# A change to a kernel

A Trainium2 kernel in raw Bass. Each change is traced through the code before it is run; then its result is given, and at the end why.

## The inputs

The reference program's inputs, by name, type and shape:

~~~text
r_white_indices: int32 [2048, 30]
r_black_indices: int32 [2048, 30]
L0_rec_ft_w: float32 [512, 4476]
L0_rec_w1: float32 [512, 1024]
L0_rec_b1: float32 [512]
L0_rec_w2: float32 [256, 512]
L0_rec_b2: float32 [256]
L0_rec_w3: float32 [128, 256]
L0_rec_b3: float32 [128]
L0_rec_wo: float32 [1, 128]
L0_rec_bo: float32 [1]
~~~

## The kernel

This version passes the check below.

~~~python
import concourse.bass as bass
from concourse import mybir
from contextlib import ExitStack
SIDES = 2
ACTIVE = 30
FEATURES = 4476
HIDDEN = 512
BATCH = 2048
TILE = 128
HIGHS = -(-FEATURES // TILE)
PADDED = HIGHS * TILE
CHUNK = 512
PAIRS = BATCH // CHUNK
ROWS = 4
GATHERED = 128
COUNTED = CHUNK - GATHERED
QUADS = COUNTED // ROWS
ALL_QUADS = SIDES * PAIRS * QUADS
INDEX_PART = (ALL_QUADS - QUADS) // 2
PAIRS_OF_INDICES = ROWS * ACTIVE
GROUP = 4
GROUPS = QUADS // GROUP
COUNTS = HIGHS * ROWS
COUNT_STRIDE = 256
UNIT_TILES = HIDDEN // TILE
SECTIONS = 5
SECTION = HIGHS // SECTIONS
SECTION_COLUMNS = SECTION * TILE
RING = 4
H1 = 512
H2 = 256
H3 = 128
MAX_FLOAT_EXPONENT_PAIR = 254
SCALED_EXPONENT = 14
def nnue_kernel(nc, indices, gather_indices, code_table, unit_matrix, ft_w, feature_rows, w1, w2, w3, biases, bo, out):
    F32, F16, I32 = mybir.dt.float32, mybir.dt.float16, mybir.dt.int32
    ALU, ACT, AX = mybir.AluOpType, mybir.ActivationFunctionType, mybir.AxisListType
    ctx = ExitStack()
    with ctx:
        def sb(name, shape, dt):
            return ctx.enter_context(nc.sbuf_tensor(name, shape, dt))
        def pb(name, shape, dt):
            return ctx.enter_context(nc.psum_tensor(name, shape, dt))
        def sem(name):
            return ctx.enter_context(nc.semaphore(name))
        weights = sb("weights", [TILE, 2, HIGHS, HIDDEN], F16)
        multihot_region = sb("multihot_region", [TILE, (HIGHS * COUNTED * (SIDES - 1) + 2 * 2 * PADDED)], F16)
        multihot = [multihot_region[:, HIGHS * COUNTED * i:HIGHS * COUNTED * (i + 1)]
                    .rearrange("p (k n) -> p k n", n=COUNTED) for i in range(SIDES)]
        mlp_region = sb("mlp_region", [TILE, 8 * H1 + 4 * H2 + 2 * H3], F32)
        hidden_region = sb("hidden_region", [TILE, H1 // TILE + SIDES * UNIT_TILES, CHUNK], F32)
        hidden1 = hidden_region[:, 0:H1 // TILE, :]
        hidden0 = hidden_region[:, H1 // TILE:, :]
        small_region = sb("small_region", [TILE, 2 * 2 * SECTION_COLUMNS], F16)
        high_hot = sb("high_hot", [PAIRS_OF_INDICES, RING, COUNTS, GROUP], F16)
        low_hot = sb("low_hot", [PAIRS_OF_INDICES, RING, TILE, GROUP], F16)
        high = sb("high", [PAIRS_OF_INDICES, ALL_QUADS], F16)
        low = sb("low", [PAIRS_OF_INDICES, ALL_QUADS], F16)
        codes = sb("codes", [PAIRS_OF_INDICES, COUNTS + TILE, GROUP], F16)
        high_codes = codes[:, 0:COUNTS, :]
        low_codes = codes[:, COUNTS:COUNTS + TILE, :]
        identity = sb("identity", [TILE, TILE], F16)
        largest = sb("largest", [TILE, UNIT_TILES], F32)
        power = sb("power", [TILE, UNIT_TILES], I32)
        unscale = sb("unscale", [TILE, UNIT_TILES], F32)
        scale = sb("scale", [TILE, UNIT_TILES], F32)
        bias = sb("bias", [TILE, 8], F32)
        bias_out = sb("bias_out", [1, 1], F32)
        listed = sb("listed", [GATHERED, PAIRS, SIDES, ACTIVE], I32)
        equal = sb("equal", [GATHERED, SIDES, ACTIVE, ACTIVE - 1], F16)
        repeated = sb("repeated", [GATHERED, SIDES, ACTIVE], F32)
        rows_wanted = sb("rows_wanted", [GATHERED, SIDES, ACTIVE], I32)
        sums = [sb(f"sums{side}", [GATHERED, HIDDEN], F32) for side in range(SIDES)]
        unit_matrix32 = sb("unit_matrix32", [TILE, TILE], F32)
        hidden_words = hidden_region[:, :, :].rearrange("p k n -> p (k n)")
        stages = [hidden_words[:, hidden_words.shape[1] - PADDED:]]
        stages += [multihot_region[:, HIGHS * COUNTED + 2 * PADDED * i:HIGHS * COUNTED + 2 * PADDED * (i + 1)]
                   .bitcast(F32) for i in range(2)]
        stages += [mlp_region[:, 0:PADDED]]
        w1_sb = mlp_region[:, 0:8 * H1].rearrange("p (k n) -> p k n", n=H1)
        w2_sb = mlp_region[:, 8 * H1:8 * H1 + 4 * H2].rearrange("p (k n) -> p k n", n=H2)
        w3_sb = mlp_region[:, 8 * H1 + 4 * H2:].rearrange("p (k n) -> p k n", n=H3)
        index = hidden_words[0:PAIRS_OF_INDICES, 0:ALL_QUADS].bitcast(I32)
        high_int = hidden_words[0:PAIRS_OF_INDICES, ALL_QUADS:ALL_QUADS + INDEX_PART].bitcast(I32)
        assert ALL_QUADS + INDEX_PART <= hidden_words.shape[1] - PADDED
        split = small_region[:, :].rearrange("p (s h n) -> p s h n", s=2, h=2)
        hidden2 = small_region[:, 0:2 * 2 * CHUNK].bitcast(F32).rearrange("p (k n) -> p k n", n=CHUNK)
        hidden3 = small_region[:, 4 * CHUNK:6 * CHUNK].bitcast(F32)
        scores = hidden2[0:1, 0, :]
        transform_banks = pb("transform", [TILE, 2, CHUNK], F32)
        transform = transform_banks[:, :, 0:COUNTED]
        counts = pb("counts", [TILE, 2, GROUP, COUNT_STRIDE], F32)
        layer = pb("layer", [TILE, 2, CHUNK], F32)
        turned = [layer[:, i, :].bitcast(F16)[:, 0:SECTION_COLUMNS] for i in range(2)]
        index_loaded = sem("index_loaded")
        codes_loaded = sem("codes_loaded")
        identity_loaded = sem("identity_loaded")
        stage_loaded = [sem(f"stage{m}_loaded") for m in range(UNIT_TILES)]
        mlp_loaded = sem("mlp_loaded")
        bias_loaded = sem("bias_loaded")
        pad_cleared = sem("pad_cleared")
        index_steps = sem("index_steps")
        onehots_ready = sem("onehots_ready")
        counted = sem("counted")
        multihot_ready = sem("multihot_ready")
        scale_steps = sem("scale_steps")
        listed_loaded = sem("listed_loaded")
        equal_cleared = sem("equal_cleared")
        repeat_steps = sem("repeat_steps")
        rows_ready = sem("rows_ready")
        gathered = [sem(f"gathered{side}") for side in range(SIDES)]
        sums_turned = sem("sums_turned")
        sums_clipped = sem("sums_clipped")
        high_split = sem("high_split")
        low_split = sem("low_split")
        high_turned = sem("high_turned")
        low_turned = sem("low_turned")
        high_placed = sem("high_placed")
        low_placed = sem("low_placed")
        transform_done = sem("transform_done")
        transform_read = sem("transform_read")
        hidden0_ready = sem("hidden0_ready")
        layer_done = sem("layer_done")
        layer_read = sem("layer_read")
        stored = sem("stored")
        LAYER_BANKS = H1 // TILE + H2 // TILE + H3 // TILE + 1
        block = ctx.enter_context(nc.Block())
        @block.sync
        def _(sp):
            sp.dma_start(index, indices).then_inc(index_loaded, 16)
            for m in range(UNIT_TILES):
                sp.dma_start(stages[m][:, 0:FEATURES], ft_w[m * TILE:(m + 1) * TILE, :])\
                    .then_inc(stage_loaded[m], 16)
            sp.dma_start(listed[:, :, :, :], gather_indices).then_inc(listed_loaded, 16)
            sp.wait_ge(high_split, UNIT_TILES * SECTIONS)
            sp.wait_ge(low_split, UNIT_TILES * SECTIONS)
            sp.dma_start(w1_sb, w1).then_inc(mlp_loaded, 16)
            sp.dma_start(w2_sb, w2).then_inc(mlp_loaded, 16)
            sp.dma_start(w3_sb, w3).then_inc(mlp_loaded, 16)
            with sp.Fori(0, PAIRS) as pair:
                sp.wait_ge(layer_read, LAYER_BANKS * pair + LAYER_BANKS)
                sp.dma_start(out[0:1, bass.ds(pair * CHUNK, CHUNK)], scores).then_inc(stored, 16)
            sp.wait_ge(stored, 16 * PAIRS)
        @block.gpsimd
        def _(pool):
            for stage in stages:
                nc.gpsimd.memset(stage[:, FEATURES:PADDED], 0.0).then_inc(pad_cleared, 1)
            nc.gpsimd.memset(equal[:, :, :, :], 0.0).then_inc(equal_cleared, 1)
            nc.gpsimd.memset(unit_matrix32[:, :], 0.0).then_inc(equal_cleared, 1)
            pool.wait_ge(equal_cleared, 2)
            nc.gpsimd.affine_select(out=unit_matrix32[:, :], in_=unit_matrix32[:, :], compare_op=ALU.not_equal,
                                    fill=1.0, base=0, pattern=[[-1, TILE]], channel_multiplier=1)\
                .then_inc(equal_cleared, 1)
            with pool.Fori(0, PAIRS) as pair:
                pool.wait_ge(rows_ready, pair + 1)
                for j in range(ACTIVE):
                    for side in range(SIDES):
                        if j:
                            pool.wait_ge(gathered[side], 16 * ACTIVE * pair + 16 * j)
                        pool.nop(nofuse=True)
                        nc.gpsimd.indirect_dma_start(
                            out=sums[side][:, :], out_offset=None, in_=feature_rows,
                            in_offset=bass.IndirectOffsetOnAxis(ap=rows_wanted[:, side, j:j + 1], axis=0),
                            compute_op=ALU.add if j else ALU.bypass).then_inc(gathered[side], 16)
        @block.vector
        def _(dve):
            def split_indices(part, first, size):
                quads = slice(first, first + size)
                to = slice(0, size)
                nc.vector.tensor_scalar(high_int[:, to], index[:, quads], 7, None,
                                        ALU.arith_shift_right).then_inc(index_steps, 1)
                dve.wait_ge(index_steps, 3 * part + 1)
                nc.vector.tensor_copy(high[:, quads], high_int[:, to]).then_inc(index_steps, 1)
                dve.wait_ge(index_steps, 3 * part + 2)
                nc.vector.scalar_tensor_tensor(out=low[:, quads], in0=high[:, quads], scalar=-float(TILE),
                                               in1=index[:, quads], op0=ALU.mult, op1=ALU.add)\
                    .then_inc(index_steps, 1)
                dve.wait_ge(index_steps, 3 * part + 3)
            def compare(group, slot, ring_full=True):
                if ring_full:
                    dve.wait_ge(counted, group - (RING - 1))
                quads = bass.ds(group * GROUP, GROUP)
                nc.vector.tensor_tensor(
                    high_hot[:, slot, :, :], high_codes,
                    high[:, quads].unsqueeze(1).to_broadcast([PAIRS_OF_INDICES, COUNTS, GROUP]), ALU.is_equal)
                nc.vector.tensor_tensor(
                    low_hot[:, slot, :, :], low_codes,
                    low[:, quads].unsqueeze(1).to_broadcast([PAIRS_OF_INDICES, TILE, GROUP]), ALU.is_equal)\
                    .then_inc(onehots_ready, 1)
            def weight_scale(m):
                dve.wait_ge(stage_loaded[m], 16)
                dve.wait_ge(pad_cleared, m + 1)
                column = slice(m, m + 1)
                nc.vector.tensor_reduce(largest[:, column], stages[m][:, :], AX.X, ALU.max,
                                        apply_absolute_value=True).then_inc(scale_steps, 1)
                dve.wait_ge(scale_steps, 4 * m + 1)
                nc.vector.tensor_scalar(power[:, column], largest[:, column].bitcast(I32), 0xFF << 23, None,
                                        ALU.bitwise_and).then_inc(scale_steps, 1)
                dve.wait_ge(scale_steps, 4 * m + 2)
                nc.vector.tensor_scalar(unscale[:, column].bitcast(I32), power[:, column],
                                        float((SCALED_EXPONENT + 1) << 23), float(SCALED_EXPONENT << 23),
                                        ALU.max, ALU.subtract).then_inc(scale_steps, 1)
                dve.wait_ge(scale_steps, 4 * m + 3)
                nc.vector.tensor_scalar(scale[:, column].bitcast(I32), unscale[:, column].bitcast(I32),
                                        -1.0, float(MAX_FLOAT_EXPONENT_PAIR << 23),
                                        ALU.mult, ALU.add).then_inc(scale_steps, 1)
                dve.wait_ge(scale_steps, 4 * m + 4)
            def split_low(n):
                m, s = divmod(n, SECTIONS)
                dve.wait_ge(high_split, n + 1)
                if n >= 2:
                    dve.wait_ge(low_turned, n - 1)
                nc.vector.scalar_tensor_tensor(
                    out=split[:, n % 2, 1, :], in0=stages[m][:, s * SECTION_COLUMNS:(s + 1) * SECTION_COLUMNS],
                    scalar=scale[:, m:m + 1], in1=split[:, n % 2, 0, :],
                    op0=ALU.mult, op1=ALU.subtract).then_inc(low_split, 1)
            def place_low(n):
                m, s = divmod(n, SECTIONS)
                dve.wait_ge(low_turned, n + 1)
                nc.vector.tensor_copy(weights[:, 1, s * SECTION:(s + 1) * SECTION, m * TILE:(m + 1) * TILE],
                                      turned[1].rearrange("p (k n) -> p k n", n=TILE))\
                    .then_inc(low_placed, 1)
            def find_rows(pair):
                for d in range(1, ACTIVE):
                    last = nc.vector.tensor_tensor(
                        equal[:, :, d:ACTIVE, d - 1], listed[:, bass.ds(pair, 1), :, d:ACTIVE].squeeze(1),
                        listed[:, bass.ds(pair, 1), :, 0:ACTIVE - d].squeeze(1), ALU.is_equal)
                last.then_inc(repeat_steps, 1)
                dve.wait_ge(repeat_steps, 2 * pair + 1)
                nc.vector.tensor_reduce(repeated[:, :, :], equal[:, :, :, :], AX.X, ALU.max)\
                    .then_inc(repeat_steps, 1)
                dve.wait_ge(repeat_steps, 2 * pair + 2)
                nc.vector.scalar_tensor_tensor(
                    out=rows_wanted[:, :, :], in0=repeated[:, :, :], scalar=float(FEATURES),
                    in1=listed[:, bass.ds(pair, 1), :, :].squeeze(1), op0=ALU.mult, op1=ALU.max)\
                    .then_inc(rows_ready, 1)
            def clip_sums(pair):
                for side in range(SIDES):
                    dve.wait_ge(sums_turned, SIDES * pair + side + 1)
                    nc.vector.tensor_scalar(
                        hidden0[:, UNIT_TILES * side:UNIT_TILES * (side + 1), COUNTED:CHUNK],
                        layer[:, side, :].rearrange("p (m n) -> p m n", n=GATHERED), 1.0, -1.0,
                        ALU.min, ALU.max).then_inc(sums_clipped, 1)
            def clip(unit_tile, bank, row, m):
                dve.wait_ge(transform_done, unit_tile + 1)
                nc.vector.tensor_scalar(hidden0[:, row, 0:COUNTED], transform[:, bank, :],
                                        unscale[:, bass.ds(m, 1)], 1.0, ALU.mult, ALU.min)\
                    .then_inc(transform_read, 1)
                dve.wait_ge(transform_read, unit_tile + 1)
                nc.vector.tensor_scalar(hidden0[:, row, 0:COUNTED], hidden0[:, row, 0:COUNTED], -1.0, None, ALU.max)\
                    .then_inc(hidden0_ready, 1)
            dve.wait_ge(index_loaded, 16)
            split_indices(0, 0, QUADS)
            dve.wait_ge(codes_loaded, 16)
            for g in range(EARLY_GROUPS):
                compare(g, g % RING, g >= RING)
            weight_scale(0)
            split_low(0)
            for s in range(SECTIONS):
                for g in second_groups(s):
                    compare(g, g % RING)
                if s + 1 < SECTIONS:
                    split_low(s + 1)
                if s > 0:
                    place_low(s - 1)
            for s in range(SECTIONS):
                for g in third_groups(s):
                    compare(g, g % RING)
                if s == HALF_FROM:
                    place_low(SECTIONS - 1)
            weight_scale(1)
            split_low(SECTIONS)
            dve.wait_ge(listed_loaded, 16)
            dve.wait_ge(equal_cleared, 1)
            find_rows(0)
            for n in range(UNIT_TILES * SECTIONS):
                m, s = divmod(n, SECTIONS)
                if n in SCALES:
                    weight_scale(SCALES[n])
                for g in first_chunk_groups(n):
                    compare(GROUPS + g, g % RING)
                for t in turned_after(n):
                    if t + 1 < UNIT_TILES * SECTIONS:
                        split_low(t + 1)
                    place_low(t)
                if n == SECTIONS - 1:
                    split_indices(1, QUADS, INDEX_PART)
                    split_indices(2, QUADS + INDEX_PART, INDEX_PART)
                if s == SECTIONS - 1:
                    clip(m, m % 2, m, m)
            def products_of(chunk, side):
                with dve.Fori(0, UNIT_TILES // 2) as half:
                    for parity in range(2):
                        m = 2 * half + parity
                        for j in range(TILE_GROUPS):
                            compare(GROUPS * chunk + GROUPS + TILE_GROUPS * m + j, (TILE_GROUPS * parity + j) % RING)
                        clip(UNIT_TILES * chunk + m, parity, UNIT_TILES * side + m, m)
            with dve.Fori(0, PAIRS - 1) as pair:
                products_of(2 * pair + 1, 1)
                clip_sums(pair)
                find_rows(pair + 1)
                products_of(2 * pair + 2, 0)
            for m in range(UNIT_TILES):
                clip(UNIT_TILES * (2 * PAIRS - 1) + m, m % 2, UNIT_TILES + m, m)
            clip_sums(PAIRS - 1)
        @block.scalar
        def _(act):
            act.dma_start(codes[:, :, :], code_table).then_inc(codes_loaded, 16)
            act.dma_start(identity[:, :], unit_matrix).then_inc(identity_loaded, 16)
            act.dma_start(bias[:, :], biases).then_inc(bias_loaded, 16)
            act.dma_start(bias_out[:, :], bo).then_inc(bias_loaded, 16)
            def place_multihot(group, bank, quad_columns, side):
                act.wait_ge(counted, group + 1)
                nc.scalar.activation(
                    multihot[side][:, :, quad_columns].rearrange("p h (q b) -> p h q b", b=ROWS),
                    counts[:, bank, :, 0:COUNTS].rearrange("p q (h b) -> p h q b", b=ROWS),
                    ACT.Sign).then_inc(multihot_ready, 1)
            def split_high(n):
                m, s = divmod(n, SECTIONS)
                if s == 0:
                    act.wait_ge(scale_steps, 4 * m + 4)
                if n >= 2:
                    act.wait_ge(low_split, n - 1)
                    act.wait_ge(high_turned, n - 1)
                columns = slice(s * SECTION_COLUMNS, (s + 1) * SECTION_COLUMNS)
                nc.scalar.activation(split[:, n % 2, 0, :], stages[m][:, columns], ACT.Copy,
                                     scale=scale[:, m:m + 1]).then_inc(high_split, 1)
            def place_high(n):
                m, s = divmod(n, SECTIONS)
                act.wait_ge(high_turned, n + 1)
                nc.scalar.activation(weights[:, 0, s * SECTION:(s + 1) * SECTION, m * TILE:(m + 1) * TILE],
                                     turned[0].rearrange("p (k n) -> p k n", n=TILE), ACT.Copy)\
                    .then_inc(high_placed, 1)
            def columns_of(g):
                return slice(g * GROUP * ROWS, (g + 1) * GROUP * ROWS)
            def columns_at(g):
                return bass.ds(g * (GROUP * ROWS), GROUP * ROWS)
            for g in range(EARLY_GROUPS):
                place_multihot(g, g % 2, columns_of(g), 0)
            split_high(0)
            split_high(1)
            for s in range(SECTIONS):
                place_high(s)
                if s + 2 < SECTIONS:
                    split_high(s + 2)
                for g in second_groups(s):
                    place_multihot(g, g % 2, columns_of(g), 0)
            for s in range(SECTIONS):
                for g in third_groups(s):
                    place_multihot(g, g % 2, columns_of(g), 0)
            split_high(SECTIONS)
            split_high(SECTIONS + 1)
            for n in range(UNIT_TILES * SECTIONS):
                groups = first_chunk_groups(n)
                if groups and groups[0] == 0:
                    act.wait_ge(low_split, 3 * SECTIONS)
                for g in groups:
                    place_multihot(GROUPS + g, g % 2, columns_of(g), 1)
                for t in turned_after(n):
                    place_high(t)
                    if t + 2 < UNIT_TILES * SECTIONS:
                        split_high(t + 2)
            def place_groups(first_group, side):
                with act.Fori(0, UNIT_TILES) as m:
                    for j in range(TILE_GROUPS):
                        g = TILE_GROUPS * m + j
                        place_multihot(first_group + g, j % 2, columns_at(g), side)
            def relu_bank(pair, bank_number, to):
                act.wait_ge(layer_done, LAYER_BANKS * pair + bank_number + 1)
                nc.scalar.activation(to, layer[:, bank_number % 2, :], ACT.Relu,
                                     bias=bias[:, bank_number:bank_number + 1]).then_inc(layer_read, 1)
            def relu_layers(pair):
                for t in range(H1 // TILE):
                    relu_bank(pair, t, hidden1[:, t, :])
                for t in range(H2 // TILE):
                    relu_bank(pair, 4 + t, hidden2[:, t, :])
                relu_bank(pair, 6, hidden3)
            def score(pair):
                act.wait_ge(layer_done, LAYER_BANKS * pair + LAYER_BANKS)
                nc.scalar.activation(scores, layer[0:1, 1, :], ACT.Identity, bias=bias_out[:, :])\
                    .then_inc(layer_read, 1)
            act.wait_ge(bias_loaded, 32)
            with act.Fori(0, PAIRS - 1) as pair:
                place_groups(GROUPS * (2 * pair + 2), 0)
                relu_layers(pair)
                place_groups(GROUPS * (2 * pair + 3), 1)
                score(pair)
                act.wait_ge(stored, 16 * pair + 16)
            relu_layers(PAIRS - 1)
            score(PAIRS - 1)
        @block.tensor
        def _(pe):
            def count(group, slot, bank, first=False):
                pe.wait_ge(onehots_ready, group + 1)
                if not first:
                    pe.wait_ge(multihot_ready, group - 1)
                for q in range(GROUP):
                    last = nc.tensor.matmul(counts[:, bank, q, 0:COUNTS], low_hot[:, slot, :, q],
                                            high_hot[:, slot, :, q], start=True, stop=True)
                last.then_inc(counted, 1)
            def turn(n):
                for part, was_placed, was_turned in ((0, high_placed, high_turned), (1, low_placed, low_turned)):
                    if part == 0:
                        pe.wait_ge(high_split, n + 1)
                    else:
                        pe.wait_ge(low_split, n + 1)
                    if n:
                        pe.wait_ge(was_placed, n)
                    for k in range(SECTION):
                        last = nc.tensor.transpose(turned[part][:, k * TILE:(k + 1) * TILE],
                                                   split[:, n % 2, part, k * TILE:(k + 1) * TILE],
                                                   identity[:, :])
                    last.then_inc(was_turned, 1)
            def multiply(side, units, bank, s, positions=slice(0, COUNTED), between=()):
                between = list(between)
                for k in range(s * SECTION, (s + 1) * SECTION):
                    for part in range(2):
                        last = nc.tensor.matmul(transform[:, bank, positions], weights[:, part, k, units],
                                                multihot[side][:, k, positions],
                                                start=(k == 0 and part == 0),
                                                stop=(k == HIGHS - 1 and part == 1))
                    if between and (k - s * SECTION) % 2 == 1:
                        count(*between.pop(0))
                for group in between:
                    count(*group)
                return last
            for g in range(EARLY_GROUPS):
                count(g, g % RING, g % 2, first=g < 2)
            pe.wait_ge(identity_loaded, 16)
            first_half = slice(0, COUNTED // 2)
            second_half = slice(COUNTED // 2, COUNTED)
            def multiply_first_half(s):
                if s == 0:
                    pe.wait_ge(multihot_ready, GROUPS // 2)
                pe.wait_ge(high_placed, s + 1)
                pe.wait_ge(low_placed, s + 1)
                multiply(0, slice(0, TILE), 0, s, first_half, [(g, g % RING, g % 2) for g in third_groups(s)])
            for s in range(SECTIONS):
                turn(s)
                for g in second_groups(s):
                    count(g, g % RING, g % 2)
                if s >= SECTIONS - HALF_FROM:
                    multiply_first_half(s - (SECTIONS - HALF_FROM))
            for s in range(HALF_FROM, SECTIONS):
                multiply_first_half(s)
            pe.wait_ge(multihot_ready, GROUPS)
            for n in range(UNIT_TILES * SECTIONS):
                m, s = divmod(n, SECTIONS)
                if m >= 2 and s == 0:
                    pe.wait_ge(transform_read, m - 1)
                if m > 0:
                    pe.wait_ge(high_placed, n + 1)
                    pe.wait_ge(low_placed, n + 1)
                last = multiply(0, slice(m * TILE, (m + 1) * TILE), m % 2, s,
                                slice(0, COUNTED) if m > 0 else second_half,
                                [(GROUPS + g, g % RING, g % 2) for g in first_chunk_groups(n)])
                if s == SECTIONS - 1:
                    last.then_inc(transform_done, 1)
                for t in turned_after(n):
                    turn(t)
            def multiply_chunk(chunk, side):
                with pe.Fori(0, UNIT_TILES // 2) as half:
                    pe.wait_ge(multihot_ready, GROUPS * chunk + GROUPS)
                    for parity in range(2):
                        m = 2 * half + parity
                        pe.wait_ge(transform_read, UNIT_TILES * chunk + m - 1)
                        counts_made = 0
                        for s in range(SECTIONS):
                            last = multiply(side, bass.ds(m * TILE, TILE), parity, s)
                            if s == SECTIONS - 1:
                                last.then_inc(transform_done, 1)
                            while counts_made < TILE_GROUPS * (s + 1) // SECTIONS:
                                count(GROUPS * chunk + GROUPS + TILE_GROUPS * m + counts_made,
                                      (TILE_GROUPS * parity + counts_made) % RING, counts_made % 2)
                                counts_made += 1
            def dense(pair, bank_number, weight, activation, inputs_ready, before):
                tiles = len(weight)
                pe.wait_ge(inputs_ready, before)
                for k in range(tiles):
                    if k == tiles - 1:
                        pe.wait_ge(inputs_ready, before + 1)
                    last = nc.tensor.matmul(layer[:, bank_number % 2, :], weight[k], activation[:, k, :],
                                            start=(k == 0), stop=(k == tiles - 1))
                last.then_inc(layer_done, 1)
            def turn_sums(pair):
                for side in range(SIDES):
                    pe.wait_ge(gathered[side], 16 * ACTIVE * pair + 16 * ACTIVE)
                    for m in range(UNIT_TILES):
                        last = nc.tensor.transpose(layer[:, side, m * GATHERED:(m + 1) * GATHERED],
                                                   sums[side][:, m * TILE:(m + 1) * TILE], unit_matrix32[:, :])
                    last.then_inc(sums_turned, 1)
            def later_layers(pair):
                banks = LAYER_BANKS * pair
                pe.wait_ge(sums_clipped, SIDES * pair + SIDES)
                for t in range(H1 // TILE):
                    if t >= 2:
                        pe.wait_ge(layer_read, banks + t - 1)
                    dense(pair, t, [w1_sb[:, k, t * TILE:(t + 1) * TILE] for k in range(SIDES * UNIT_TILES)],
                          hidden0, hidden0_ready, SIDES * UNIT_TILES * pair + 7)
                for t in range(H2 // TILE):
                    if t == 1:
                        pe.wait_ge(layer_read, banks + 4)
                    dense(pair, 4 + t, [w2_sb[:, k, t * TILE:(t + 1) * TILE] for k in range(H1 // TILE)],
                          hidden1, layer_read, banks + 3)
                dense(pair, 6, [w3_sb[:, k, :] for k in range(H2 // TILE)], hidden2, layer_read, banks + 5)
            def output_layer(pair):
                pe.wait_ge(layer_read, LAYER_BANKS * pair + 7)
                nc.tensor.matmul(layer[0:1, 1, :], bias[:, 7:8], hidden3, start=True, stop=True)\
                    .then_inc(layer_done, 1)
            pe.wait_ge(mlp_loaded, 48)
            pe.wait_ge(equal_cleared, 3)
            pe.wait_ge(bias_loaded, 32)
            with pe.Fori(0, PAIRS - 1) as pair:
                multiply_chunk(2 * pair + 1, 1)
                turn_sums(pair)
                later_layers(pair)
                multiply_chunk(2 * pair + 2, 0)
                output_layer(pair)
            pe.wait_ge(layer_read, LAYER_BANKS * (PAIRS - 1))
            pe.wait_ge(multihot_ready, GROUPS * SIDES * PAIRS)
            for m in range(UNIT_TILES):
                pe.wait_ge(transform_read, UNIT_TILES * (SIDES * PAIRS - 1) + m - 1)
                for s in range(SECTIONS):
                    last = multiply(1, slice(m * TILE, (m + 1) * TILE), m % 2, s)
                last.then_inc(transform_done, 1)
            turn_sums(PAIRS - 1)
            later_layers(PAIRS - 1)
            output_layer(PAIRS - 1)
TILE_GROUPS = GROUPS // UNIT_TILES
EARLY_GROUPS = 9
LATE_GROUPS = EARLY_GROUPS + 2 * SECTIONS
def second_groups(s):
    return range(EARLY_GROUPS + 2 * s, EARLY_GROUPS + 2 * s + 2)
def third_groups(s):
    if s < HALF_FROM:
        return range(0)
    rest, steps, s = GROUPS - LATE_GROUPS, SECTIONS - HALF_FROM, s - HALF_FROM
    return range(LATE_GROUPS + rest * s // steps, LATE_GROUPS + rest * (s + 1) // steps)
HALF_FROM = 3
SCALES = {1: 2, 8: 3}
def turned_after(n):
    def through(n):
        return max(SECTIONS, min(UNIT_TILES * SECTIONS, n + 3 + (n >= 7) + (n >= 9)))
    return range(through(n - 1), through(n))
def first_chunk_groups(n):
    first, last = 11, UNIT_TILES * SECTIONS
    if n < first:
        return range(0)
    return range(GROUPS * (n - first) // (last - first), GROUPS * (n - first + 1) // (last - first))
def kernel(**inputs):
    import numpy as np
    import concourse.bacc as bacc
    from concourse.bass_utils import run_bass_kernel_spmd
    def counted(name):
        a = np.asarray(inputs[name]).reshape(PAIRS, CHUNK, ACTIVE)[:, :COUNTED]
        a = a.reshape(PAIRS, QUADS, ROWS, ACTIVE)
        return a.transpose(2, 3, 0, 1).reshape(PAIRS_OF_INDICES, PAIRS, QUADS)
    def gathered(name):
        return np.asarray(inputs[name]).reshape(PAIRS, CHUNK, ACTIVE)[:, COUNTED:].transpose(1, 0, 2)
    def both(side):
        return np.ascontiguousarray(np.stack([side("r_white_indices"), side("r_black_indices")], axis=2))
    def tiled(name):
        a = np.asarray(inputs["L0_rec_" + name]).T
        return np.ascontiguousarray(a.reshape(-1, TILE, a.shape[1]).transpose(1, 0, 2))
    def columns(name):
        return np.asarray(inputs["L0_rec_" + name]).reshape(-1, TILE).T
    owner = np.arange(PAIRS_OF_INDICES)[:, None, None] // ACTIVE
    high_codes = np.where(np.arange(ROWS)[None, None, :] == owner, np.arange(HIGHS)[None, :, None], -1)
    low_codes = np.broadcast_to(np.arange(TILE), (PAIRS_OF_INDICES, TILE))
    codes = np.concatenate([high_codes.reshape(PAIRS_OF_INDICES, COUNTS), low_codes], axis=1)
    arrays = {
        "indices": both(counted).reshape(PAIRS_OF_INDICES, ALL_QUADS),
        "gather_indices": both(gathered),
        "codes": np.repeat(codes[:, :, None], GROUP, axis=2).astype(np.float16),
        "identity": np.eye(TILE, dtype=np.float16),
        "ft_w": np.ascontiguousarray(inputs["L0_rec_ft_w"]),
        "feature_rows": np.pad(np.asarray(inputs["L0_rec_ft_w"]).T, ((0, 1), (0, 0))),
        "w1": tiled("w1"), "w2": tiled("w2"), "w3": tiled("w3"),
        "biases": np.ascontiguousarray(np.concatenate(
            [columns("b1"), columns("b2"), columns("b3"), columns("wo")], axis=1)),
        "bo": np.asarray(inputs["L0_rec_bo"]).reshape(1, 1),
    }
    nc = bacc.Bacc("TRN2", target_bir_lowering=False, num_devices=1)
    args = {name: nc.dram_tensor(f"{name}_dram", a.shape, mybir.dt.from_np(a.dtype), kind="ExternalInput").ap()
            for name, a in arrays.items()}
    out = nc.dram_tensor("scores_dram", (1, BATCH), mybir.dt.float32, kind="ExternalOutput").ap()
    nnue_kernel(nc, *args.values(), out)
    result = run_bass_kernel_spmd(nc, [{f"{name}_dram": a for name, a in arrays.items()}], core_ids=[0])
    return result.results[0]["scores_dram"].reshape(BATCH)
~~~

## The check

Each version is built for the chip and then run in the instruction-level simulator with its race detector on. The run must end, and the outputs must be finite and agree with the reference within bounds. A version can fail by a data race, a semaphore race, a deadlock, NaN or inf, wrong values, a read of memory that it has not written, or a refusal by the build. The simulator fills memory that was never written with NaN and refuses most reads of bytes that still belong to an earlier tile. The race detector takes semaphore waits and drains, with what follows from them, as order. Queue order serves between TensorE's matmuls and transposes, except in the row-tile case below; on another engine it does not order a compute instruction's write after an earlier compute instruction's read, whatever the distance. It also counts as data races, when nothing orders them, two engines on one PSUM bank and 32-partition quadrant, reads included; two matmuls from different row tiles of one tiling mode into one bank and quadrant; and two Pool instructions in which different Q7 cores both read or both write the same 16 partitions, the cores being counted from each operand's start partition. A wait on an engine's compute instruction covers its earlier compute instructions. Most reads of SBUF or PSUM bytes last written under another tensor's name are refused, padding included.

## Change 1, to the kernel above

~~~diff
--- before.py
+++ after.py
@@ -12,7 +12,8 @@
 CHUNK = 512
 PAIRS = BATCH // CHUNK
 ROWS = 4
-GATHERED = 128
+CHAINS = 3
+GATHERED = CHAINS * TILE // SIDES
 COUNTED = CHUNK - GATHERED
 QUADS = COUNTED // ROWS
 ALL_QUADS = SIDES * PAIRS * QUADS
@@ -26,7 +27,7 @@
 SECTIONS = 5
 SECTION = HIGHS // SECTIONS
 SECTION_COLUMNS = SECTION * TILE
-RING = 4
+RING = 5
 H1 = 512
 H2 = 256
 H3 = 128
@@ -59,18 +60,17 @@
         codes = sb("codes", [PAIRS_OF_INDICES, COUNTS + TILE, GROUP], F16)
         high_codes = codes[:, 0:COUNTS, :]
         low_codes = codes[:, COUNTS:COUNTS + TILE, :]
-        identity = sb("identity", [TILE, TILE], F16)
         largest = sb("largest", [TILE, UNIT_TILES], F32)
         power = sb("power", [TILE, UNIT_TILES], I32)
         unscale = sb("unscale", [TILE, UNIT_TILES], F32)
         scale = sb("scale", [TILE, UNIT_TILES], F32)
         bias = sb("bias", [TILE, 8], F32)
         bias_out = sb("bias_out", [1, 1], F32)
-        listed = sb("listed", [GATHERED, PAIRS, SIDES, ACTIVE], I32)
-        equal = sb("equal", [GATHERED, SIDES, ACTIVE, ACTIVE - 1], F16)
-        repeated = sb("repeated", [GATHERED, SIDES, ACTIVE], F32)
-        rows_wanted = sb("rows_wanted", [GATHERED, SIDES, ACTIVE], I32)
-        sums = [sb(f"sums{side}", [GATHERED, HIDDEN], F32) for side in range(SIDES)]
+        listed = sb("listed", [TILE, PAIRS, CHAINS, ACTIVE], I32)
+        equal = sb("equal", [TILE, CHAINS, ACTIVE, ACTIVE - 1], F16)
+        repeated = sb("repeated", [TILE, CHAINS, ACTIVE], F16)
+        rows_wanted = sb("rows_wanted", [TILE, CHAINS, ACTIVE], I32)
+        sums = [sb(f"sums{chain}", [TILE, HIDDEN], F32) for chain in range(CHAINS)]
         unit_matrix32 = sb("unit_matrix32", [TILE, TILE], F32)
         hidden_words = hidden_region[:, :, :].rearrange("p k n -> p (k n)")
         stages = [hidden_words[:, hidden_words.shape[1] - PADDED:]]
@@ -82,7 +82,9 @@
         w3_sb = mlp_region[:, 8 * H1 + 4 * H2:].rearrange("p (k n) -> p k n", n=H3)
         index = hidden_words[0:PAIRS_OF_INDICES, 0:ALL_QUADS].bitcast(I32)
         high_int = hidden_words[0:PAIRS_OF_INDICES, ALL_QUADS:ALL_QUADS + INDEX_PART].bitcast(I32)
-        assert ALL_QUADS + INDEX_PART <= hidden_words.shape[1] - PADDED
+        identity_at = hidden_words.shape[1] - PADDED - TILE // 2
+        identity = hidden_words[:, identity_at:identity_at + TILE // 2].bitcast(F16)
+        assert ALL_QUADS + INDEX_PART <= identity_at and identity_at + TILE // 2 <= H1 // TILE * CHUNK
         split = small_region[:, :].rearrange("p (s h n) -> p s h n", s=2, h=2)
         hidden2 = small_region[:, 0:2 * 2 * CHUNK].bitcast(F32).rearrange("p (k n) -> p k n", n=CHUNK)
         hidden3 = small_region[:, 4 * CHUNK:6 * CHUNK].bitcast(F32)
@@ -108,7 +110,7 @@
         equal_cleared = sem("equal_cleared")
         repeat_steps = sem("repeat_steps")
         rows_ready = sem("rows_ready")
-        gathered = [sem(f"gathered{side}") for side in range(SIDES)]
+        gathered = [sem(f"gathered{chain}") for chain in range(CHAINS)]
         sums_turned = sem("sums_turned")
         sums_clipped = sem("sums_clipped")
         high_split = sem("high_split")
@@ -154,14 +156,14 @@
             with pool.Fori(0, PAIRS) as pair:
                 pool.wait_ge(rows_ready, pair + 1)
                 for j in range(ACTIVE):
-                    for side in range(SIDES):
+                    for chain in range(CHAINS):
                         if j:
-                            pool.wait_ge(gathered[side], 16 * ACTIVE * pair + 16 * j)
+                            pool.wait_ge(gathered[chain], 16 * ACTIVE * pair + 16 * j)
                         pool.nop(nofuse=True)
                         nc.gpsimd.indirect_dma_start(
-                            out=sums[side][:, :], out_offset=None, in_=feature_rows,
-                            in_offset=bass.IndirectOffsetOnAxis(ap=rows_wanted[:, side, j:j + 1], axis=0),
-                            compute_op=ALU.add if j else ALU.bypass).then_inc(gathered[side], 16)
+                            out=sums[chain][:, :], out_offset=None, in_=feature_rows,
+                            in_offset=bass.IndirectOffsetOnAxis(ap=rows_wanted[:, chain, j:j + 1], axis=0),
+                            compute_op=ALU.add if j else ALU.bypass).then_inc(gathered[chain], 16)
         @block.vector
         def _(dve):
             def split_indices(part, first, size):
@@ -235,12 +237,15 @@
                     in1=listed[:, bass.ds(pair, 1), :, :].squeeze(1), op0=ALU.mult, op1=ALU.max)\
                     .then_inc(rows_ready, 1)
             def clip_sums(pair):
-                for side in range(SIDES):
-                    dve.wait_ge(sums_turned, SIDES * pair + side + 1)
-                    nc.vector.tensor_scalar(
-                        hidden0[:, UNIT_TILES * side:UNIT_TILES * (side + 1), COUNTED:CHUNK],
-                        layer[:, side, :].rearrange("p (m n) -> p m n", n=GATHERED), 1.0, -1.0,
-                        ALU.min, ALU.max).then_inc(sums_clipped, 1)
+                for chain in range(CHAINS):
+                    dve.wait_ge(sums_turned, CHAINS * pair + chain + 1)
+                    if chain < SIDES:
+                        to = hidden0[:, UNIT_TILES * chain:UNIT_TILES * (chain + 1), COUNTED:COUNTED + TILE]
+                        units = layer[:, chain, :].rearrange("p (m n) -> p m n", n=TILE)
+                    else:
+                        to = hidden0[:, :, COUNTED + TILE:CHUNK].rearrange("p (s m) n -> p s m n", s=SIDES)
+                        units = layer[:, 0, :].rearrange("p (m s n) -> p s m n", s=SIDES, m=UNIT_TILES)
+                    nc.vector.tensor_scalar(to, units, 1.0, -1.0, ALU.min, ALU.max).then_inc(sums_clipped, 1)
             def clip(unit_tile, bank, row, m):
                 dve.wait_ge(transform_done, unit_tile + 1)
                 nc.vector.tensor_scalar(hidden0[:, row, 0:COUNTED], transform[:, bank, :],
@@ -292,8 +297,8 @@
                 with dve.Fori(0, UNIT_TILES // 2) as half:
                     for parity in range(2):
                         m = 2 * half + parity
-                        for j in range(TILE_GROUPS):
-                            compare(GROUPS * chunk + GROUPS + TILE_GROUPS * m + j, (TILE_GROUPS * parity + j) % RING)
+                        for j in range(TILE_GROUPS * parity, TILE_GROUPS * (parity + 1)):
+                            compare(GROUPS * chunk + GROUPS + 2 * TILE_GROUPS * half + j, j % RING)
                         clip(UNIT_TILES * chunk + m, parity, UNIT_TILES * side + m, m)
             with dve.Fori(0, PAIRS - 1) as pair:
                 products_of(2 * pair + 1, 1)
@@ -306,7 +311,7 @@
         @block.scalar
         def _(act):
             act.dma_start(codes[:, :, :], code_table).then_inc(codes_loaded, 16)
-            act.dma_start(identity[:, :], unit_matrix).then_inc(identity_loaded, 16)
+            act.dma_start(identity, unit_matrix).then_inc(identity_loaded, 16)
             act.dma_start(bias[:, :], biases).then_inc(bias_loaded, 16)
             act.dma_start(bias_out[:, :], bo).then_inc(bias_loaded, 16)
             def place_multihot(group, bank, quad_columns, side):
@@ -361,9 +366,9 @@
                     if t + 2 < UNIT_TILES * SECTIONS:
                         split_high(t + 2)
             def place_groups(first_group, side):
-                with act.Fori(0, UNIT_TILES) as m:
-                    for j in range(TILE_GROUPS):
-                        g = TILE_GROUPS * m + j
+                with act.Fori(0, UNIT_TILES // 2) as half:
+                    for j in range(2 * TILE_GROUPS):
+                        g = 2 * TILE_GROUPS * half + j
                         place_multihot(first_group + g, j % 2, columns_at(g), side)
             def relu_bank(pair, bank_number, to):
                 act.wait_ge(layer_done, LAYER_BANKS * pair + bank_number + 1)
@@ -409,7 +414,7 @@
                     for k in range(SECTION):
                         last = nc.tensor.transpose(turned[part][:, k * TILE:(k + 1) * TILE],
                                                    split[:, n % 2, part, k * TILE:(k + 1) * TILE],
-                                                   identity[:, :])
+                                                   identity)
                     last.then_inc(was_turned, 1)
             def multiply(side, units, bank, s, positions=slice(0, COUNTED), between=()):
                 between = list(between)
@@ -470,8 +475,8 @@
                             if s == SECTIONS - 1:
                                 last.then_inc(transform_done, 1)
                             while counts_made < TILE_GROUPS * (s + 1) // SECTIONS:
-                                count(GROUPS * chunk + GROUPS + TILE_GROUPS * m + counts_made,
-                                      (TILE_GROUPS * parity + counts_made) % RING, counts_made % 2)
+                                j = TILE_GROUPS * parity + counts_made
+                                count(GROUPS * chunk + GROUPS + 2 * TILE_GROUPS * half + j, j % RING, j % 2)
                                 counts_made += 1
             def dense(pair, bank_number, weight, activation, inputs_ready, before):
                 tiles = len(weight)
@@ -483,15 +488,17 @@
                                             start=(k == 0), stop=(k == tiles - 1))
                 last.then_inc(layer_done, 1)
             def turn_sums(pair):
-                for side in range(SIDES):
-                    pe.wait_ge(gathered[side], 16 * ACTIVE * pair + 16 * ACTIVE)
+                for chain in range(CHAINS):
+                    pe.wait_ge(gathered[chain], 16 * ACTIVE * pair + 16 * ACTIVE)
+                    if chain == 2:
+                        pe.wait_ge(sums_clipped, CHAINS * pair + 1)
                     for m in range(UNIT_TILES):
-                        last = nc.tensor.transpose(layer[:, side, m * GATHERED:(m + 1) * GATHERED],
-                                                   sums[side][:, m * TILE:(m + 1) * TILE], unit_matrix32[:, :])
+                        last = nc.tensor.transpose(layer[:, chain % 2, m * TILE:(m + 1) * TILE],
+                                                   sums[chain][:, m * TILE:(m + 1) * TILE], unit_matrix32[:, :])
                     last.then_inc(sums_turned, 1)
             def later_layers(pair):
                 banks = LAYER_BANKS * pair
-                pe.wait_ge(sums_clipped, SIDES * pair + SIDES)
+                pe.wait_ge(sums_clipped, CHAINS * pair + CHAINS)
                 for t in range(H1 // TILE):
                     if t >= 2:
                         pe.wait_ge(layer_read, banks + t - 1)
@@ -527,7 +534,8 @@
             later_layers(PAIRS - 1)
             output_layer(PAIRS - 1)
 TILE_GROUPS = GROUPS // UNIT_TILES
-EARLY_GROUPS = 9
+assert 2 * TILE_GROUPS % RING == 0
+EARLY_GROUPS = 8
 LATE_GROUPS = EARLY_GROUPS + 2 * SECTIONS
 def second_groups(s):
     return range(EARLY_GROUPS + 2 * s, EARLY_GROUPS + 2 * s + 2)
@@ -557,6 +565,8 @@
         return a.transpose(2, 3, 0, 1).reshape(PAIRS_OF_INDICES, PAIRS, QUADS)
     def gathered(name):
         return np.asarray(inputs[name]).reshape(PAIRS, CHUNK, ACTIVE)[:, COUNTED:].transpose(1, 0, 2)
+    white, black = gathered("r_white_indices"), gathered("r_black_indices")
+    chains = [white[:TILE], black[:TILE], np.concatenate([white[TILE:], black[TILE:]])]
     def both(side):
         return np.ascontiguousarray(np.stack([side("r_white_indices"), side("r_black_indices")], axis=2))
     def tiled(name):
@@ -570,7 +580,7 @@
     codes = np.concatenate([high_codes.reshape(PAIRS_OF_INDICES, COUNTS), low_codes], axis=1)
     arrays = {
         "indices": both(counted).reshape(PAIRS_OF_INDICES, ALL_QUADS),
-        "gather_indices": both(gathered),
+        "gather_indices": np.ascontiguousarray(np.stack(chains, axis=2)),
         "codes": np.repeat(codes[:, :, None], GROUP, axis=2).astype(np.float16),
         "identity": np.eye(TILE, dtype=np.float16),
         "ft_w": np.ascontiguousarray(inputs["L0_rec_ft_w"]),
~~~

### Trace

1. The diff, hunk by hunk.
- Constants: `CHAINS = 3`, `GATHERED` 128→192, so `COUNTED` 384→320, QUADS 80, ALL_QUADS 640, INDEX_PART 280, GROUPS 20, TILE_GROUPS 5. `RING` 4→5.
- Allocations: `identity` tensor removed; `listed`, `equal`, `rows_wanted`, `sums` get three chains; `repeated` becomes F16.
- `identity` becomes F16 words inside `hidden_region`, with an assert.
- `gathered`: three semaphores. Pool loops over chains.
- `clip_sums`: three clips, the third with 4-D views of layer bank 0.
- `products_of`, `place_groups`, `multiply_chunk`: slots and count banks run over a half of ten groups.
- ACT's identity DMA and `turn`'s operand use the new view.
- `turn_sums`, `later_layers`: three chains, bank `chain % 2`, new `sums_clipped` wait.
- `EARLY_GROUPS` 9→8, new assert. Host: `gather_indices` stacked as chains.

2. Space, in bytes per partition. weights 71680, multihot_region (11200+17920)·2 = 58240, mlp 21504, hidden 24576, small 7168, high_hot 5·140·4·2 = 5600, low_hot 5120, high and low 2560, codes 2144, four small vectors 64, biases 36, listed 1440, equal 5220, repeated 180, rows_wanted 360, sums 6144, unit_matrix32 512. The total is 212548. The Trainium skill (SBUF) gives about 208 KiB usable. That leaves about 300. Rounding every tensor up to 32 bytes adds about 156, leaving about 100. It fits by these figures, narrowly; any small constants the builder adds cannot be read here.

3. Regions. `multihot[1]` is 11200:22400 of 29120; stages 1 and 2 are 11200:20160 and 20160:29120. Before ACT places group 20, `act.wait_ge(low_split, 3 * SECTIONS)` requires `split_low(14)`, which itself waited for `high_split` 15, so both stages are fully read. This closes.

4. Who destroys `identity`? `hidden_words` is 6144 wide, stage 0 starts at 1664, so `identity_at` = 1600 and the view is 1600:1664. `index` and `high_int` end at 920; both assert terms hold (920 ≤ 1600, 1664 ≤ 2048). `hidden0` starts at 2048, so clips miss it. `hidden1` row 3 (1536:2048) hits it, written by `relu_bank(pair, 3, ...)` after `layer_done`, which PE increments after all `turn` calls. PE waits `identity_loaded` before the first read. The bitcast gives [128, 128] F16, the dtype of `split`, in the same named tensor. It closes.

5. Ring. `compare` waits `counted >= group - 4`: the group five earlier is counted, matching slot `% 5`. GROUPS = 20 is a multiple of 5, so `g % RING` for group 20+g agrees. In the loops the base 20·chunk+20+10·half is also a multiple of 5: half 0 parity 1 runs j = 5..9, slots 0..4, on both DVE and PE. PSUM bank j % 2 equals group parity because the base is even; ACT uses j = 0..9 with the same `j % 2`. Count 25 waits `multihot_ready >= 24`, so group 23, its bank's last user, is placed. Closed.

6. Prologue order. Early groups 0..7; second groups 8..17; third groups 18 and 19 at s = 3, 4. The first half is 160 columns, ten groups, and `wait_ge(multihot_ready, GROUPS // 2)` asks for 10. ACT reaches 10 after its s = 0 pair, which needs only `turn(0)` and PE counts 8, 9. Does DVE block PE? `compare(13)` needs counted 9, made in PE's s = 0; `compare(17)` needs 13, made in s = 2; `compare(18)` needs 14, also s = 2. `place_low(4)` follows `compare(18)` and needs `turn(4)`, which PE does before counting 18. `turn(4)` needs `place_low(3)`, in DVE's s = 4 second loop. No cycle.

7. First chunk: 20 groups over n = 11..19 come as 2,2,2,2,3,2,2,2,3. A section has seven k, popping at offsets 1, 3 and 5, so three fit. At n = 10 `turned_after` reaches t = 14, and DVE has issued `split_low(15)`, so ACT's wait of 15 is met before n = 11. `split_indices` parts cover 80:360 and 360:640 at n = 4, before group 20. The last group, 159, ends at quad 640.

8. Main loop counts: `while counts_made < TILE_GROUPS * (s + 1) // SECTIONS` gives one per section, five per tile, ten per half. ACT columns reach 19·16+16 = 320. Could ACT overwrite a multihot side still read? It waits for a count that PE issues after the previous chunk's matmuls, and TensorE queue order serves. Closed.

9. `turn_sums`, pair 0. Chain 0 fills layer bank 0, chain 1 bank 1. DVE clips chain 0 and makes `sums_clipped` 1; PE waits `CHAINS * pair + 1` before chain 2 rewrites bank 0. DVE's clip of chain 1 reads bank 1 meanwhile: a different bank. `later_layers` waits 3 before dense writes bank 0. Pair 3: waits of 10 and 12, with sums_turned reaching 12. Neither side waits on the other's later step.

10. Is the layer free when `turn_sums(pair + 1)` starts? `score(pair)` reads bank 1. The preceding `multiply_chunk` counts groups of the next chunk, whose `multihot_ready` waits need ACT placements issued after `score(pair)`. The final pair waits `layer_read` 24 explicitly. Ordered.

11. Chain 2 meaning. Host `gathered` gives (192, 4, 30); the third chain is white 64 rows then black 64, and the stack is (128, 4, 3, 30), the shape of `listed`. After the transpose, column m·128 + s·64 + n holds side s. The view `"p (m s n) -> p s m n"` is [128, 2, 4, 64], as is `hidden0[:, :, 448:512]` split by `(s m)`, rows 0..3 white and 4..7 black. Three free dimensions fit the 4-D tensor layout that the Trainium skill gives for an operand (SBUF). One PSUM input, F32: legal. Clips fill 320:448 and 448:512, so hidden0 is complete.

12. Gathers. Each `gathered[chain]` has one DMA in flight; j ≥ 1 waits 16·30·pair + 16·j, giving the accumulate its required completion wait. `rows_wanted` and `sums` are reused only after `find_rows(pair + 1)`, which follows DVE's waits for all three `sums_turned`; PE had waited every chain's full count. Chain 2 is included, so the new buffer is not overtaken.

13. Is F16 `repeated` a fault? The values are 0 or 1 and the reduction is `ALU.max`, not a sum, so F16 is exact; 4476·1 is formed in FP32 before the I32 write. A builder check against low-precision accumulation would have no accumulation here, though its text is not visible. `equal` is memset whole, so no unwritten lane is read. The previous reader of `equal` is covered by its own pair's second `repeat_steps` wait, and that of `repeated` by the next pair's first.

14. Weighing. No certain fault appears. The riskiest new access is chain 2's transpose into layer bank 0, closed by `pe.wait_ge(sums_clipped, CHAINS * pair + 1)`. Residual doubts are the few spare bytes of SBUF and the F16 reduce output, both a matter for the build. The forecast is a pass.

Verdict before the run: it passes the check (chance of passing: 84 in 100).

### Result

The version passed the check.

## Why change 1 passed

A near version failed with a data race:

~~~text
PsumBankConflict: PSUM bank conflict (core 0): PE WRITE(counts) and the earlier Activation READ(counts) both use PSUM bank 2, partitions 0-31, and nothing orders them: the earlier instruction is Activation instruction #89 and engine PE is only synchronized with Activation instructions through #88.
Prior Instruction I-1899 : ACT Activation out=[dt.float16@multihot_region_set:R[Activation_tmp_1897][[29120, 128], [320, 35], [1, 16]]] in=[dt.float32@counts_set:[[2048, 128], [4, 35], [256, 4], [1, 4]], 0, 1, 0] func=ActivationFunctionType.Sign  update:S[multihot_ready]++1
[cut]
~~~

From that version to this one:

~~~diff
--- before.py
+++ after.py
@@ -298,6 +298,6 @@
                     for parity in range(2):
                         m = 2 * half + parity
-                        for j in range(TILE_GROUPS):
-                            compare(GROUPS * chunk + GROUPS + TILE_GROUPS * m + j, (TILE_GROUPS * parity + j) % RING)
+                        for j in range(TILE_GROUPS * parity, TILE_GROUPS * (parity + 1)):
+                            compare(GROUPS * chunk + GROUPS + 2 * TILE_GROUPS * half + j, j % RING)
                         clip(UNIT_TILES * chunk + m, parity, UNIT_TILES * side + m, m)
             with dve.Fori(0, PAIRS - 1) as pair:
@@ -367,7 +367,7 @@
                         split_high(t + 2)
             def place_groups(first_group, side):
-                with act.Fori(0, UNIT_TILES) as m:
-                    for j in range(TILE_GROUPS):
-                        g = TILE_GROUPS * m + j
+                with act.Fori(0, UNIT_TILES // 2) as half:
+                    for j in range(2 * TILE_GROUPS):
+                        g = 2 * TILE_GROUPS * half + j
                         place_multihot(first_group + g, j % 2, columns_at(g), side)
             def relu_bank(pair, bank_number, to):
@@ -476,6 +476,6 @@
                                 last.then_inc(transform_done, 1)
                             while counts_made < TILE_GROUPS * (s + 1) // SECTIONS:
-                                count(GROUPS * chunk + GROUPS + TILE_GROUPS * m + counts_made,
-                                      (TILE_GROUPS * parity + counts_made) % RING, counts_made % 2)
+                                j = TILE_GROUPS * parity + counts_made
+                                count(GROUPS * chunk + GROUPS + 2 * TILE_GROUPS * half + j, j % RING, j % 2)
                                 counts_made += 1
             def dense(pair, bank_number, weight, activation, inputs_ready, before):
@@ -535,4 +535,5 @@
             output_layer(PAIRS - 1)
 TILE_GROUPS = GROUPS // UNIT_TILES
+assert 2 * TILE_GROUPS % RING == 0
 EARLY_GROUPS = 8
 LATE_GROUPS = EARLY_GROUPS + 2 * SECTIONS
~~~

The weak place is the alternation of the two `counts` slots. `count` waits `multihot_ready, group - 1`, so when PE writes group g, ACT is known to have placed groups only through g-2. That is enough only if consecutive groups alternate slots.

In the starting kernel 24 groups gave `TILE_GROUPS` 6, so restarting the slot number at each tile kept the alternation. Here 20 groups give 5, an odd number. The new code counts `j` from 0 to 9 over a half, with base `2 * TILE_GROUPS * half`, so `j % 2` stays the group's parity in `multiply_chunk` and `place_groups`.

The near version used `counts_made % 2` on PE and restarted `j % 2` at every tile on ACT. Groups 44 and 45 of the first loop trip would both take slot 0. The count of 45 waits for 44 placements, groups 0 to 43, so ACT may still be reading group 44. The message says this: PE writes `counts` while ACT #89 reads it, with order known only through #88. It prints no group number, so 44 and 45 are the likely pair.

The deciding rule is the check's PSUM bank rule. The Trainium skill (PSUM) likewise says that a TensorE write against a ScalarE read in one bank and quadrant raises an error and mostly gives the reader wrong data.

On a chip. No chip run of this version is shown, and a pass in the simulator leaves that open.

The trace in hindsight. The forecast was right. Step 5 decided it: the even base keeps `j % 2` equal to the group parity, and count 25 waits for 24 placements, which covers group 23. The space sum is 212548 bytes, and 32-byte rounding leaves only about 100 of about 208 KiB. The result settles the two build doubts of steps 2 and 13: the narrow SBUF fit and the F16 output of the max reduction were accepted. Both had rested partly on builder behaviour that is not printed.

To carry over. When a new size changes how many groups a loop trip handles, check whether a double-buffer index restarted in each trip still alternates across trips, since a wait on the group two back protects only strict alternation.
